# A change to a kernel

A Trainium2 kernel in raw Bass. Each change is traced through the code before it is run; then its result is given, and at the end why.

## The inputs

From the reference program:

~~~python
kernel_name = 'mk_adaln_ffn_d1_seqx_r4_145234'
_drawn_inputs = setup_inputs
def setup_inputs(seed: int=0):
    np.random.seed(seed)
    _w = jnp.asarray
    def _rec_inputs():
        import jax
        import jax.numpy as jnp
        _rk = jax.random.key(seed)
        x = -7.109e-05 + 0.9999 * jax.random.normal(jax.random.fold_in(_rk, 1), (128, 64, 1024), jnp.float32)
        _lenS = 64 - jax.random.randint(jax.random.fold_in(_rk, 7), (128,), 0, max(1, 64 // 4) + 1, jnp.int32)
        _lenS2 = 64 - jax.random.randint(jax.random.fold_in(_rk, 8), (128,), 0, max(1, 64 // 4) + 1, jnp.int32)
        itok_B_0_15 = jax.random.randint(jax.random.fold_in(_rk, 11), (128,), 0, 16, jnp.int32)
        return (x, itok_B_0_15)
    x, itok_B_0_15 = _rec_inputs()
    def _L0_cond_setup():
        import jax, jax.numpy as jnp
        import numpy as np
        NUM_CONDITIONS = 16
        IN_CH = 64
        OUT_CH = 64
        B = 64
        T = 1024
        key = jax.random.key(seed)
        k_x, k_w, k_c = jax.random.split(key, 3)
        x = jax.random.normal(k_x, (B, IN_CH, T), dtype=jnp.float32)
        bound = float(np.sqrt(6.0 / IN_CH))
        weights = jax.random.uniform(k_w, (NUM_CONDITIONS, IN_CH, OUT_CH), dtype=jnp.float32, minval=-bound, maxval=bound)
        condition = jax.random.randint(k_c, (B,), 0, NUM_CONDITIONS, dtype=jnp.int64)
        return {'x': x, 'weights': weights, 'condition': condition}
    _L0_cond_all = _L0_cond_setup()
    _L0_cond_in = {k: v for k, v in _L0_cond_all.items() if k in ('weights',)}
    del _L0_cond_all
    def _L0_ffn_setup():
        import jax, jax.numpy as jnp
        import numpy as np
        C_CLAMP = 0.5
        EPS = 1e-06
        key = jax.random.key(seed)
        ks = jax.random.split(key, 6)
        B_, S, D, O, R, E = (4, 512, 1024, 1024, 16, 8)
        x = jax.random.normal(ks[0], (B_, S, D), dtype=jnp.float32)
        W = jax.random.normal(ks[1], (O, D), dtype=jnp.float32) * (1.0 / np.sqrt(D))
        b = jax.random.normal(ks[2], (O,), dtype=jnp.float32) * 0.01
        A = jax.random.normal(ks[3], (E, D, R), dtype=jnp.float32) * (1.0 / np.sqrt(D))
        Bm = jax.random.normal(ks[4], (E, R, O), dtype=jnp.float32) * (1.0 / np.sqrt(R))
        p_scores = jax.random.uniform(ks[5], (E,), dtype=jnp.float32)
        return {'x': x, 'W': W, 'b': b, 'A': A, 'B': Bm, 'p_scores': p_scores}
    _L0_ffn_all = _L0_ffn_setup()
    _L0_ffn_in = {k: v for k, v in _L0_ffn_all.items() if k in ('W', 'b', 'A', 'B', 'p_scores')}
    del _L0_ffn_all
    return {'x': x, 'itok_B_0_15': itok_B_0_15, 'L0_cond_weights': _L0_cond_in['weights'], 'L0_ffn_W': _L0_ffn_in['W'], 'L0_ffn_b': _L0_ffn_in['b'], 'L0_ffn_A': _L0_ffn_in['A'], 'L0_ffn_B': _L0_ffn_in['B'], 'L0_ffn_p_scores': _L0_ffn_in['p_scores']}
def setup_inputs(seed=0):
    import zlib
    import numpy as np
    out = dict(_drawn_inputs(seed))
    spreads = {}
    factors = {'L0_ffn_b': 8.0}
    for name, (base, spread) in spreads.items():
        noise = np.random.default_rng([zlib.crc32(name.encode()), seed]).standard_normal(out[name].shape)
        drawn = base * np.exp(spread * noise) if base else spread * noise
        out[name] = jnp.asarray(drawn.astype(out[name].dtype))
    for name, factor in factors.items():
        out[name] = (out[name] * factor).astype(out[name].dtype)
    return out
~~~

## The kernel

This version passes the check below. Parts that the changes do not touch are left out, as marked.

~~~python
import concourse.bass as bass
from concourse import mybir
from contextlib import ExitStack
def conditioned_clamped_low_rank_linear_kernel(
    nc: bass.Bass,
    x: bass.AP,
    condition: bass.AP,
    cond_w: bass.AP,
    w: bass.AP,
    b: bass.AP,
    a: bass.AP,
    bm: bass.AP,
    p_scores: bass.AP,
    out: bass.AP,
):
    fp32 = mybir.dt.float32
    fp32r = mybir.dt.float32r
    bf16 = mybir.dt.bfloat16
    i32 = mybir.dt.int32
    ALU = mybir.AluOpType
    ACT = mybir.ActivationFunctionType
    B, C, D = x.shape
    E = cond_w.shape[1]
    _, X, R = a.shape
    P = 128
    PER = P // C
    TILES = B // PER
    PAIRS = TILES // 2
    KC = D // P
    HC = KC // 2
    H = D // 2
    XR = X * R
    WARM = 8
    STEPS = PAIRS // 2
    CLAMP, EPS = 0.5, 1e-6
    W11, W21, W22, T1, T2, T3, T4 = range(7)
    W12 = T4
    W_ORDER = (W11, W12, W21, W22)
    T_ORDER = (T4, T2, T1, T3)
    S1, S2, S3, S4 = range(4)
    S_ORDER = (S2, S3, S1, S4)
    assert (C * PER, XR, H, D % P, TILES % 4) == (P, P, 512, 0, 0) and STEPS >= 3
    x_tiles = x.rearrange("(n q) c t -> n (q c) t", q=PER)
    out_tiles = out.rearrange("(n q) c t -> n (q c) t", q=PER)
    w_blocks = {n: w[h * H:(h + 1) * H, o * H:(o + 1) * H].rearrange("(k p) o -> k p o", p=P)
                for n, h, o in ((W11, 0, 0), (W12, 0, 1), (W21, 1, 0), (W22, 1, 1))}
    ctx = ExitStack()
    with ctx:
        def sb(name, shape, dt):
            return ctx.enter_context(nc.sbuf_tensor(name, shape, dt))
        def pb(name, shape):
            return ctx.enter_context(nc.psum_tensor(name, shape, fp32))
        def sem(name):
            return ctx.enter_context(nc.semaphore(name))
        with ExitStack() as loaded:
            w_hi_raw, w_lo_raw = (loaded.enter_context(nc.sbuf_tensor(name, [P, 7, HC, H], fp32))
                                  for name in ("w_hi_raw", "w_lo_raw"))
            a_lo_raw = loaded.enter_context(nc.sbuf_tensor("a_lo_raw", [P, KC, XR], fp32))
            b_lo_raw = loaded.enter_context(nc.sbuf_tensor("b_lo_raw", [P, D], fp32))
# ... lines 60 to 65 left out
        bias = sb("bias", [P, 3, H], fp32)
        mixer = sb("mixer", [P, 2, P], fp32)
        x_in = sb("x_in", [P, 4, D], fp32)
# ... lines 69 to 76 left out
        z0 = sb("z0", [P, 2, D], fp32)
        z1 = sb("z1", [P, D], fp32)
        squares = sb("squares", [P, D], bf16)
        cond_ids = sb("cond_ids", [1, B], i32)
        stats = sb("stats", [P, 24], fp32)
        half = stats[:, 0:1]
        p_col = stats[:, 1:2]
        table_out = stats[:, 2:3]
        z11_sq, z12_sq = stats[:, 3:4], stats[:, 4:5]
        def stat(n, r):
            return stats[:, 6 + 2 * n + r:7 + 2 * n + r]
        Z_SQ, M_SQ, NORM_Z, NORM_M, TWICE_M, HALF_OVER_M, GAMMA = range(7)
        lo, up_ = slice(0, H), slice(H, D)
        idle = squares[:, lo]
        raw11 = w_hi_raw[:, T1, :, :]
# ... lines 92 to 97 left out
        b_raw = b_lo_raw[:, :]
# ... lines 99 to 102 left out
        m_ps = pb("m_ps", [P, D])
        u_ps = pb("u_ps", [P, H])
        m_last_ps = mix_ps[:, :, :].rearrange("p h n -> p (h n)")
        x_loaded = [sem(f"x_loaded{s}") for s in range(4)]
        mixer_loaded = [sem(f"mixer_loaded{r}") for r in range(2)]
        out0_stored = sem("out0_stored")
        out1_stored = sem("out1_stored")
        w_loaded = {n: [sem(f"w{name}_{k}_loaded") for k in range(HC)]
                    for n, name in ((W11, "11"), (W12, "12"), (W21, "21"), (W22, "22"))}
        ids_loaded = sem("ids_loaded")
        a_loaded = sem("a_loaded")
        bm_loaded = sem("bm_loaded")
        p_loaded = sem("p_loaded")
# ... lines 116 to 118 left out
        mixer_zeroed = sem("mixer_zeroed")
        bias_difference_ready = sem("bias_difference_ready")
# ... lines 121 to 132 left out
        bm_scaled = sem("bm_scaled")
        b_hi_ready = sem("b_hi_ready")
        b_lo_ready = sem("b_lo_ready")
        mix_done = sem("mix_done")
# ... lines 137 to 151 left out
        z12_ready = sem("z12_ready")
        z21_ready = sem("z21_ready")
        z22_ready = sem("z22_ready")
        z11_squared = sem("z11_squared")
        z12_squared = sem("z12_squared")
        z1_squared = sem("z1_squared")
        m_squared = [sem(f"m{r}_squared") for r in range(2)]
        z0_sum_ready = sem("z0_sum_ready")
        norm_z_ready = [sem(f"norm_z{r}_ready") for r in range(2)]
        norm_m_ready = [sem(f"norm_m{r}_ready") for r in range(2)]
        residual0_ready = sem("residual0_ready")
        residual1_ready = sem("residual1_ready")
# ... lines 164 to 166 left out
        m_done = [sem(f"m{r}_done") for r in range(2)]
        twice_m_ready = [sem(f"twice_m{r}_ready") for r in range(2)]
        over_m_ready = [sem(f"over_m{r}_ready") for r in range(2)]
        gamma_ready = [sem(f"gamma{r}_ready") for r in range(2)]
        out0_ready = sem("out0_ready")
        out1_ready = sem("out1_ready")
        def steps(engine, step):
            step(0, True, False)
            with engine.Fori(1, STEPS - 1) as i:
                step(i, False, False)
            step(STEPS - 1, False, True)
        def halves(t, h):
            return 2 * t + h + 1
        def s_count(p, n):
            return 4 * (p - 1) + S_ORDER.index(n) + 1
        def w_count(n, k):
            return HC * W_ORDER.index(n) + k + 1
        def t_count(n, g):
            return 2 * T_ORDER.index(n) + g + 1
        def chunks(operand, g):
            return operand[:, 2 * g:2 * g + 2, :]
        def y_part(tile, r, h):
            return tile[:, h * HC:(h + 1) * HC, r * P:(r + 1) * P]
        def mixed(h):
            return mix_ps[:, h, :].rearrange("p (k n) -> p k n", k=HC)
        def mixed_1(h):
            return m_ps[:, h * H:(h + 1) * H].rearrange("p (k n) -> p k n", k=HC)
        def first_condition(engine, t, q):
            n = t * PER + q
            return engine.value_load(condition.rearrange("(o n) -> o n", o=1)[:, n:n + 1], min_val=0, max_val=E - 1)
        def first_mixer(t, q):
            return mixer[q * C:(q + 1) * C, t, q * C:(q + 1) * C]
        def cond_block(e):
            return cond_w[:, bass.ds(e, 1), :].rearrange("c e d -> c (e d)")
        def s_raw(n):
            return {S1: s14[:, 0, :, :], S4: s14[:, 1, :, :], S2: s23[:, 0, :, :], S3: s23[:, 1, :, :]}[n]
        block = ctx.enter_context(nc.Block())
        @block.sync
        def _(sp):
            def load_mixer(t, r):
                for q in range(PER):
                    e = sp.value_load(cond_ids[0:1, bass.ds(t * PER + q, 1)], min_val=0, max_val=E - 1)
                    sp.dma_start(mixer[q * C:(q + 1) * C, r, q * C:(q + 1) * C],
                                 cond_w[:, bass.ds(e, 1), :].rearrange("c e d -> c (e d)")
                                 ).then_inc(mixer_loaded[r], 16)
            def load_w(n, chunks_of_w=range(HC)):
                for k in chunks_of_w:
                    sp.dma_start(raw[n][:, k, :], w_blocks[n][k]).then_inc(w_loaded[n][k], 16)
            sp.dma_start(x_in[:, 0, :], x_tiles[0]).then_inc(x_loaded[0], 16)
            sp.wait_ge(mixer_zeroed, 1)
            sp.dma_start(first_mixer(0, 0), cond_block(first_condition(sp, 0, 0))).then_inc(mixer_loaded[0], 16)
            sp.dma_start(x_in[:, 1, :], x_tiles[1]).then_inc(x_loaded[1], 16)
            sp.dma_start(first_mixer(1, 0), cond_block(first_condition(sp, 1, 0))).then_inc(mixer_loaded[1], 16)
            load_w(W11, (2, 3))
            load_w(W12)
            sp.dma_start(cond_ids[:, :], condition.rearrange("(o n) -> o n", o=1)).then_inc(ids_loaded, 16)
            load_w(W21)
            sp.dma_start(a_raw, a.rearrange("(k p) e r -> p k (e r)", p=P)).then_inc(a_loaded, 16)
            load_w(W22)
            sp.dma_start(p_col, p_scores.rearrange("(e o) -> e o", o=1).unsqueeze(1)
                         .to_broadcast([X, R, 1])).then_inc(p_loaded, 16)
            sp.dma_start(b_raw, bm.rearrange("e r o -> (e r) o")).then_inc(bm_loaded, 16)
            sp.dma_start(bias[:, 0:2, :], b.rearrange("(o h n) -> o h n", o=1, h=2).to_broadcast([P, 2, H])
                         ).then_inc(bias_loaded, 16)
            for r in range(2):
                sp.dma_start(x_in[:, 2 + r, :], x_tiles[2 + r]).then_inc(x_loaded[2 + r], 16)
            sp.wait_ge(ids_loaded, 16)
            for r in range(2):
                sp.wait_ge(mix_done, halves(r, 1))
                load_mixer(2 + r, r)
            def step(i, first, last):
                for j in range(2):
                    p = 2 * i + j
                    opening, closing = first and j == 0, last and j == 1
                    if opening:
                        continue
                    if not closing:
                        sp.wait_ge(residual1_ready, p)
                        sp.dma_start(x_in[:, 2 * (1 - j) + 1, :], x_tiles[2 * p + 3]
                                     ).then_inc(x_loaded[2 * (1 - j) + 1], 16)
                        sp.wait_ge(mix_done, halves(2 * p + 1, 1))
                        load_mixer(2 * p + 3, 1)
                    sp.wait_ge(out1_ready, p)
                    sp.dma_start(out_tiles[2 * p - 1], z1[:, :]).then_inc(out1_stored, 16)
                    if not closing:
                        sp.wait_ge(residual0_ready, 2 * p)
                        sp.dma_start(x_in[:, 2 * (1 - j), :], x_tiles[2 * p + 2]
                                     ).then_inc(x_loaded[2 * (1 - j)], 16)
                        load_mixer(2 * p + 2, 0)
                    sp.wait_ge(out0_ready, p)
                    sp.dma_start(out_tiles[2 * p - 2], z0[:, 1 - j, :]).then_inc(out0_stored, 16)
            steps(sp, step)
            sp.wait_ge(out1_ready, PAIRS)
            sp.dma_start(out_tiles[TILES - 1], z1[:, :]).then_inc(out1_stored, 16)
            for h, c in enumerate((lo, up_)):
                sp.wait_ge(out0_ready, PAIRS + h)
                sp.dma_start(out_tiles[TILES - 2][:, c], z0[:, 1, c]).then_inc(out0_stored, 16)
            sp.wait_ge(out0_stored, 16 * (PAIRS + 1))
            sp.wait_ge(out1_stored, 16 * PAIRS)
        @block.gpsimd
        def _(pool):
            def make_s1(p):
                pool.wait_ge(s2_made, p)
                nc.gpsimd.tensor_tensor(s14[:, 0, :, :], s23[:, 0, :, :], s14[:, 0, :, :], ALU.add).then_inc(s1_made, 1)
            def make_s4(p):
                pool.wait_ge(s2_made, p)
                nc.gpsimd.tensor_tensor(s14[:, 1, :, :], s14[:, 1, :, :], s23[:, 0, :, :],
                                        ALU.subtract).then_inc(s4_made, 1)
            def residual1(p, slot):
                pool.wait_ge(z1_squared, p + 1)
                nc.gpsimd.tensor_tensor(z1[:, :], z1[:, :], x_in[:, slot, :], ALU.add).then_inc(residual1_ready, 1)
            def residual0(p, par, h):
                cols = slice(h * H, (h + 1) * H)
                pool.wait_ge(z12_squared if h else z11_squared, p + 1)
                nc.gpsimd.tensor_tensor(z0[:, par, cols], z0[:, par, cols], x_in[:, 2 * par, cols],
                                        ALU.add).then_inc(residual0_ready, 1)
            def norm_z0(p):
                pool.wait_ge(z11_squared, p + 1)
                pool.wait_ge(z12_squared, p + 1)
                nc.gpsimd.tensor_tensor(stat(Z_SQ, 0), z11_sq, z12_sq, ALU.add).then_inc(z0_sum_ready, 1)
                pool.wait_ge(z0_sum_ready, p + 1)
                nc.gpsimd.tensor_tensor(stat(NORM_Z, 0), stat(Z_SQ, 0), half, ALU.pow).then_inc(norm_z_ready[0], 1)
            def norm_z1(p):
                pool.wait_ge(z1_squared, p + 1)
                nc.gpsimd.tensor_tensor(stat(NORM_Z, 1), stat(Z_SQ, 1), half, ALU.pow).then_inc(norm_z_ready[1], 1)
            def norm_m(p, r):
                pool.wait_ge(m_squared[r], p + 1)
                nc.gpsimd.tensor_tensor(stat(NORM_M, r), stat(M_SQ, r), half, ALU.pow).then_inc(norm_m_ready[r], 1)
            nc.gpsimd.memset(squares[:, :], 0.0).then_inc(idle_set, 1)
            nc.gpsimd.memset(half, 0.5).then_inc(half_set, 1)
            pool.wait_ge(half_set, 1)
            def step(i, first, last):
                for j in range(2):
                    p = 2 * i + j
                    opening = first and j == 0
                    if first and j == 1:
                        norm_z1(0)
                        norm_m(0, 1)
                        norm_z0(0)
                    elif not opening:
                        norm_z1(p - 1)
                        residual1(p - 1, 2 * (1 - j) + 1)
                        norm_m(p - 1, 1)
                        make_s1(p)
                        norm_z0(p - 1)
                        residual0(p - 1, 1 - j, 1)
                        make_s4(p)
                    if not opening:
                        residual0(p, j, 0)
                        norm_m(p - 1, 0)
            steps(pool, step)
            norm_z1(PAIRS - 1)
            norm_m(PAIRS - 1, 1)
            norm_m(PAIRS - 1, 0)
            norm_z0(PAIRS - 1)
        @block.scalar
        def _(act):
            def split_w(n, chunks_of_w=range(HC)):
                for k in chunks_of_w:
                    act.wait_ge(w_loaded[n][k], 16)
                    nc.scalar.copy(w_hi[:, n, k, :], raw[n][:, k, :]).then_inc(w_hi_ready, 1)
            def split_t(n, g):
                act.wait_ge({T1: t1_made, T2: t2_made, T3: t3_made, T4: t4_made}[n], g + 1)
                if n == T4:
                    act.wait_ge(plain_done, 4)
                elif n == T1:
                    act.wait_ge(w_lo_ready, w_count(W11, HC - 1))
                elif n == T3:
                    act.wait_ge(t_lo_ready, t_count(T4, g))
                nc.scalar.copy(chunks(w_hi[:, n, :, :], g), chunks(raw_t[n], g)).then_inc(t_hi_ready, 1)
            def split_y(t, r, h, source=mixed):
                act.wait_ge(mix_done, halves(t, h))
                nc.scalar.copy(y_part(y_hi, r, h), source(h)).then_inc(y_hi_ready, 1)
            def copy_y(p, h, first):
                if not first:
                    act.wait_ge(s_lo_ready, s_count(p - 1, S4 if h else S1))
                nc.scalar.copy(s14[:, h, :, :], mixed(h)).then_inc(y_copied, 1)
            def split_s(p, n, first=False):
                act.wait_ge({S1: s1_made, S2: s2_made, S3: s3_made, S4: s4_made}[n], p)
                if not first:
                    act.wait_ge(p_done[{S1: 5, S2: 6, S3: 7, S4: 3}[n]], p - 1)
                nc.scalar.copy(s_hi[:, n, :, :], s_raw(n)).then_inc(s_hi_ready, 1)
            def split_u(p, first):
                act.wait_ge(u_done, p + 1)
                if not first:
                    act.wait_ge(m_done[0], p)
                nc.scalar.copy(u_hi[:, :], u_ps[:, 0:2 * P]).then_inc(u_hi_ready, 1)
            def square_z11(p, par, opening):
                act.wait_ge(z11_ready, p + 1)
                if not opening:
                    act.wait_ge(z12_squared, p)
                    act.wait_ge(z0_sum_ready, p)
                nc.scalar.activation(squares[:, lo], z0[:, par, lo], ACT.Square,
                                     accum_out=z11_sq).then_inc(z11_squared, 1)
            def square_z12(p, par, before):
                act.wait_ge(z12_ready, p + 1)
                act.wait_ge(before, p + 1)
                nc.scalar.activation(squares[:, lo], z0[:, par, up_], ACT.Square,
                                     accum_out=z12_sq).then_inc(z12_squared, 1)
            def square_z1(p, opening):
                act.wait_ge(z21_ready, p + 1)
                act.wait_ge(z22_ready, p + 1)
                if opening:
                    act.wait_ge(z11_squared, 1)
                else:
                    act.wait_ge(m_squared[0], p)
                    act.wait_ge(norm_z_ready[1], p)
                nc.scalar.activation(squares[:, :], z1[:, :], ACT.Square,
                                     accum_out=stat(Z_SQ, 1)).then_inc(z1_squared, 1)
            def square_m1(p, opening):
                act.wait_ge(m_done[1], p + 1)
                act.wait_ge(z1_squared, p + 1)
                if not opening:
                    act.wait_ge(norm_m_ready[1], p)
                nc.scalar.activation(squares[:, :], m_ps[:, :], ACT.Square,
                                     accum_out=stat(M_SQ, 1)).then_inc(m_squared[1], 1)
            def square_m0(p, first, after_z11=True):
                act.wait_ge(m_done[0], p + 1)
                if after_z11:
                    act.wait_ge(z11_squared, p + 2)
                else:
                    act.wait_ge(m_squared[1], p + 1)
                if not first:
                    act.wait_ge(norm_m_ready[0], p)
                nc.scalar.activation(squares[:, :], (m_ps[:, :] if after_z11 else m_last_ps), ACT.Square,
                                     accum_out=stat(M_SQ, 0)).then_inc(m_squared[0], 1)
            act.wait_ge(mixer_zeroed, 1)
            act.dma_start(first_mixer(0, 1), cond_block(first_condition(act, 0, 1))).then_inc(mixer_loaded[0], 16)
            for k in range(2):
                act.dma_start(raw11[:, k, :], w_blocks[W11][k]).then_inc(w_loaded[W11][k], 16)
            act.dma_start(first_mixer(1, 1), cond_block(first_condition(act, 1, 1))).then_inc(mixer_loaded[1], 16)
            act.wait_ge(half_set, 1)
            nc.scalar.activation(table_out, half, ACT.Square).then_inc(table_loaded, 1)
            split_y(0, 0, 0)
            split_w(W11, (0,))
            split_y(0, 0, 1)
            split_w(W11, (1, 2, 3))
            for h in range(2):
                split_y(1, 1, h, mixed_1)
            split_w(W12)
            split_w(W21)
            act.wait_ge(a_loaded, 16)
            nc.scalar.copy(a_hi[:, :, :], a_raw).then_inc(a_hi_ready, 1)
            split_w(W22)
            act.wait_ge(bm_scaled, 1)
            nc.scalar.copy(b_hi[:, :], b_raw).then_inc(b_hi_ready, 1)
            square_z11(0, 0, True)
            split_u(0, True)
            for h in range(2):
                split_y(2, 0, h)
                copy_y(1, h, True)
            split_t(T4, 0)
            split_t(T4, 1)
            split_t(T2, 0)
            for h in range(2):
                split_y(3, 1, h)
            split_t(T2, 1)
            square_z1(0, True)
            square_m1(0, True)
            square_z12(0, 0, m_squared[1])
            split_s(1, S2, True)
            split_t(T1, 0)
            split_t(T1, 1)
            split_s(1, S3, True)
            split_t(T3, 0)
            split_t(T3, 1)
            split_s(1, S1, True)
            def step(i, first, last):
                for j in range(2):
# ... lines 436 to 449 left out
                    if not closing:
                        for h in range(2):
                            split_y(2 * p + 2, 0, h)
                            copy_y(p + 1, h, False)
                        for h in range(2):
                            split_y(2 * p + 3, 1, h)
                    square_z1(p, False)
                    square_m1(p, False)
            steps(act, step)
            square_m0(PAIRS - 1, False, False)
            square_z12(PAIRS - 1, 1, m_squared[0])
        @block.vector
        def _(dve):
            def split_w(n, chunks_of_w=range(HC)):
                for k in chunks_of_w:
                    dve.wait_ge(w_hi_ready, w_count(n, k))
                    nc.vector.tensor_tensor(w_lo[:, n, k, :], raw[n][:, k, :], w_hi[:, n, k, :].bitcast(fp32),
                                            ALU.subtract).then_inc(w_lo_ready, 1)
            def make_t3(g):
                nc.vector.tensor_tensor(chunks(raw_t[T3], g), chunks(raw22, g), chunks(raw12, g), ALU.subtract
                                        ).then_inc(t3_made, 1)
            def make_t1(g):
                dve.wait_ge(t3_made, g + 1)
                dve.wait_ge(w_lo_ready, w_count(W12, 2 * g + 1))
                nc.vector.tensor_tensor(chunks(raw_t[T1], g), chunks(raw12, g), chunks(raw11, g), ALU.subtract
                                        ).then_inc(t1_made, 1)
            def make_t2(g):
                dve.wait_ge(t1_made, g + 1)
                dve.wait_ge(w_lo_ready, w_count(W22, 2 * g + 1))
                nc.vector.tensor_tensor(chunks(raw_t[T2], g), chunks(raw22, g), chunks(raw_t[T1], g), ALU.subtract
                                        ).then_inc(t2_made, 1)
            def make_t4(g):
                dve.wait_ge(t2_made, g + 1)
                dve.wait_ge(w_lo_ready, w_count(W21, 2 * g + 1))
                nc.vector.tensor_tensor(chunks(raw_t[T4], g), chunks(raw21, g), chunks(raw_t[T2], g), ALU.subtract
                                        ).then_inc(t4_made, 1)
            def split_t(n, g):
                dve.wait_ge(t_hi_ready, t_count(n, g))
                if n == T2:
                    dve.wait_ge(t4_made, g + 1)
                elif n == T1:
                    dve.wait_ge(t2_made, g + 1)
                nc.vector.tensor_tensor(chunks(w_lo[:, n, :, :], g), chunks(raw_t[n], g),
                                        chunks(w_hi[:, n, :, :], g).bitcast(fp32), ALU.subtract
                                        ).then_inc(t_lo_ready, 1)
            def split_y(p, r, h, opening=False, source=mixed):
                dve.wait_ge(y_hi_ready, halves(2 * p + r, h))
                if r == 0 and not opening:
                    dve.wait_ge(y_copied, 2 * p + h - 1)
                nc.vector.tensor_tensor(y_part(y_lo, r, h), source(h), y_part(y_hi, r, h).bitcast(fp32),
                                        ALU.subtract).then_inc(y_lo_ready, 1)
            def make_s3(p, first):
                dve.wait_ge(y_copied, 2 * p - 1)
                if not first:
                    dve.wait_ge(s_lo_ready, s_count(p - 1, S3))
                nc.vector.tensor_tensor(s23[:, 1, :, :], s14[:, 0, :, :], mixed(0), ALU.subtract).then_inc(s3_made, 1)
            def make_s2(p, first):
                dve.wait_ge(s3_made, p)
                if not first:
                    dve.wait_ge(s1_made, p - 1)
                    dve.wait_ge(s4_made, p - 1)
                nc.vector.tensor_tensor(s23[:, 0, :, :], mixed(1), s23[:, 1, :, :], ALU.subtract).then_inc(s2_made, 1)
            def split_s(p, n):
                dve.wait_ge(s_hi_ready, s_count(p, n))
                nc.vector.tensor_tensor(s_lo[:, n, :, :], s_raw(n), s_hi[:, n, :, :].bitcast(fp32),
                                        ALU.subtract).then_inc(s_lo_ready, 1)
            def split_u(p):
                dve.wait_ge(u_hi_ready, p + 1)
                nc.vector.tensor_tensor(u_lo[:, :], u_ps[:, 0:2 * P], u_hi[:, :].bitcast(fp32),
                                        ALU.subtract).then_inc(u_lo_ready, 1)
            def make_gamma(p, r):
                dve.wait_ge(norm_m_ready[r], p + 1)
                nc.vector.tensor_scalar(stat(TWICE_M, r), stat(NORM_M, r), EPS, 1.0 / CLAMP, ALU.add,
                                        ALU.mult).then_inc(twice_m_ready[r], 1)
                dve.wait_ge(twice_m_ready[r], p + 1)
                nc.vector.reciprocal(stat(HALF_OVER_M, r), stat(TWICE_M, r)).then_inc(over_m_ready[r], 1)
                dve.wait_ge(norm_z_ready[r], p + 1)
                dve.wait_ge(over_m_ready[r], p + 1)
                nc.vector.tensor_scalar(stat(GAMMA, r), stat(NORM_Z, r), stat(HALF_OVER_M, r), 1.0, ALU.mult,
                                        ALU.min).then_inc(gamma_ready[r], 1)
            def add_m0(p, par):
                dve.wait_ge(gamma_ready[0], p + 1)
                dve.wait_ge(residual0_ready, 2 * p + 2)
                nc.vector.scalar_tensor_tensor(out=z0[:, par, :], in0=m_ps[:, :], scalar=stat(GAMMA, 0), in1=z0[:, par, :],
                                               op0=ALU.mult, op1=ALU.add).then_inc(out0_ready, 1)
            def add_m1(p):
                dve.wait_ge(gamma_ready[1], p + 1)
                dve.wait_ge(residual1_ready, p + 1)
                nc.vector.scalar_tensor_tensor(out=z1[:, :], in0=m_ps[:, :], scalar=stat(GAMMA, 1), in1=z1[:, :],
                                               op0=ALU.mult, op1=ALU.add).then_inc(out1_ready, 1)
            def make_u2(p, par):
                dve.wait_ge(p_done[6], p)
                dve.wait_ge(p1_biased, p)
                nc.vector.tensor_tensor(z0[:, par, up_], b_ps[:, :], z0[:, par, up_], ALU.add).then_inc(u2_ready, 1)
            def make_u3(p, par):
                dve.wait_ge(p_done[7], p)
                dve.wait_ge(u2_ready, p)
                nc.vector.tensor_tensor(z1[:, up_], b_ps[:, :], z0[:, par, up_], ALU.add).then_inc(u3_ready, 1)
            def make_z11(p, par):
                dve.wait_ge(p_done[2], p)
                nc.vector.tensor_tensor(z0[:, par, lo], b_ps[:, :], bias[:, 0, :], ALU.add).then_inc(z11_ready, 1)
            def make_z12(p, par):
                dve.wait_ge(p_done[3], p)
                nc.vector.tensor_tensor(z0[:, par, up_], c_ps[:, :], z0[:, par, up_], ALU.add).then_inc(z12_ready, 1)
            def make_z22(p):
                dve.wait_ge(p_done[5], p)
                nc.vector.tensor_tensor(z1[:, up_], c_ps[:, :], z1[:, up_], ALU.add).then_inc(z22_ready, 1)
            def add_p4_bias(p):
                dve.wait_ge(p_done[4], p)
                dve.wait_ge(out1_stored, 16 * p)
                nc.vector.tensor_tensor(z1[:, lo], a_ps[:, :], bias[:, 2, :], ALU.add).then_inc(p4_biased, 1)
            def bias_p1(p, par):
                dve.wait_ge(p_done[1], p)
                nc.vector.tensor_tensor(z0[:, par, up_], b_ps[:, :], bias[:, 1, :], ALU.add).then_inc(p1_biased, 1)
            nc.vector.memset(mixer[:, :, :], 0.0).then_inc(mixer_zeroed, 1)
            split_y(0, 0, 0, True)
            split_w(W11, (0,))
# ... lines 567 to 569 left out
                split_y(0, 1, h, True, mixed_1)
            split_w(W12)
            split_w(W21)
            dve.wait_ge(a_hi_ready, 1)
            nc.vector.tensor_tensor(a_lo[:, :, :], a_raw, a_hi[:, :, :].bitcast(fp32), ALU.subtract).then_inc(a_lo_ready, 1)
            split_w(W22)
            dve.wait_ge(bm_loaded, 16)
            dve.wait_ge(p_loaded, 16)
            nc.vector.tensor_scalar(b_raw, b_raw, p_col, None, ALU.mult).then_inc(bm_scaled, 1)
            make_t3(0)
            make_t3(1)
            dve.wait_ge(bias_loaded, 16)
            dve.wait_ge(plain_done, 5)
            nc.vector.tensor_tensor(z0[:, 0, lo], b_ps[:, :], bias[:, 0, :], ALU.add).then_inc(z11_ready, 1)
            dve.wait_ge(b_hi_ready, 1)
            nc.vector.tensor_tensor(b_lo[:, :], b_raw, b_hi[:, :].bitcast(fp32), ALU.subtract).then_inc(b_lo_ready, 1)
            make_t1(0)
            make_t1(1)
            dve.wait_ge(plain_done, 6)
            nc.vector.tensor_tensor(z1[:, lo], a_ps[:, :], bias[:, 0, :], ALU.add).then_inc(z21_ready, 1)
            make_t2(0)
            make_t2(1)
            split_u(0)
            dve.wait_ge(plain_done, 7)
            nc.vector.tensor_tensor(z0[:, 0, up_], c_ps[:, :], bias[:, 1, :], ALU.add).then_inc(z12_ready, 1)
            make_t4(0)
            for h in range(2):
                split_y(1, 0, h)
            make_t4(1)
            dve.wait_ge(plain_done, 8)
            nc.vector.tensor_tensor(z1[:, up_], m_ps[:, lo], bias[:, 1, :], ALU.add).then_inc(z22_ready, 1)
            split_t(T4, 0)
            split_t(T4, 1)
            split_y(1, 1, 0)
            make_s3(1, True)
            split_y(1, 1, 1)
            make_s2(1, True)
            split_t(T2, 0)
            bias_p1(1, 1)
            dve.wait_ge(z1_squared, 1)
            nc.vector.tensor_tensor(z1[:, :], z1[:, :], x_in[:, 1, :], ALU.add).then_inc(residual1_ready, 1)
            make_gamma(0, 1)
            add_m1(0)
            split_t(T2, 1)
            split_s(1, S2)
            dve.wait_ge(s2_made, 1)
            nc.vector.tensor_tensor(s14[:, 0, :, :], s23[:, 0, :, :], s14[:, 0, :, :], ALU.add).then_inc(s1_made, 1)
            split_t(T1, 0)
            make_z11(1, 1)
            split_t(T1, 1)
            nc.vector.tensor_tensor(bias[:, 2, :], bias[:, 0, :], bias[:, 1, :], ALU.subtract
                                    ).then_inc(bias_difference_ready, 1)
            split_s(1, S3)
            split_s(1, S1)
            nc.vector.tensor_tensor(s14[:, 1, :, :], s14[:, 1, :, :], s23[:, 0, :, :], ALU.subtract).then_inc(s4_made, 1)
            split_t(T3, 0)
            dve.wait_ge(bias_difference_ready, 1)
            add_p4_bias(1)
            dve.wait_ge(z12_squared, 1)
            nc.vector.tensor_tensor(z0[:, 0, :], z0[:, 0, :], x_in[:, 0, :], ALU.add).then_inc(residual0_ready, 2)
            split_t(T3, 1)
            make_u2(1, 1)
            split_s(1, S4)
            def step(i, first, last):
                for j in range(2):
                    p = 2 * i + j
# ... lines 636 to 638 left out
                    if not first:
# ... lines 640 to 642 left out
                        add_m1(p - 1)
                        dve.wait_ge(out0_stored, 16 * (p - 1))
                        bias_p1(p, j)
                        for n in (S3, S1, S4):
# ... lines 647 to 659 left out
                    dve.wait_ge(u3_ready, p)
                    nc.vector.tensor_tensor(z1[:, lo], z1[:, lo], z1[:, up_], ALU.add).then_inc(z21_ready, 1)
                    dve.wait_ge(z21_ready, p + 1)
                    make_z22(p)
                    if not closing:
                        split_y(p + 1, 1, 0)
                        make_s3(p + 1, False)
                        split_y(p + 1, 1, 1)
                        make_s2(p + 1, False)
            steps(dve, step)
            dve.wait_ge(z1_squared, PAIRS)
            nc.vector.tensor_tensor(z1[:, :], z1[:, :], x_in[:, 3, :], ALU.add).then_inc(residual1_ready, 1)
            make_z12(PAIRS - 1, 1)
            make_gamma(PAIRS - 1, 1)
            add_m1(PAIRS - 1)
            dve.wait_ge(z12_squared, PAIRS)
            nc.vector.tensor_tensor(z0[:, 1, up_], z0[:, 1, up_], x_in[:, 2, up_], ALU.add).then_inc(residual0_ready, 1)
            make_gamma(PAIRS - 1, 0)
            dve.wait_ge(gamma_ready[0], PAIRS)
            dve.wait_ge(residual0_ready, 2 * PAIRS)
            for c in (lo, up_):
                nc.vector.scalar_tensor_tensor(out=z0[:, 1, c], in0=m_last_ps[:, c], scalar=stat(GAMMA, 0),
                                               in1=z0[:, 1, c], op0=ALU.mult, op1=ALU.add).then_inc(out0_ready, 1)
        @block.tensor
        def _(pe):
            def mix(r, slot, h, source=mixed):
                for k in range(HC):
                    made = nc.tensor.matmul(source(h)[:, k, :],
                                            x_in[:, slot, (h * HC + k) * P:(h * HC + k + 1) * P],
                                            mixer[:, r, :], start=True, stop=True)
                made.then_inc(mix_done, 1)
            def product(bank, hi, lo_, n, start=True, stop=True, w_arrives=False, group_open=False):
                for k in range(HC):
                    if w_arrives:
# ... lines 694 to 701 left out
                return summed
            def product_y(bank, r, h, n, start=True):
                return product(bank[:, :], y_part(y_hi, r, h), y_part(y_lo, r, h), n, start)
            def product_s(bank, s, n, start=True):
                return product(bank[:, :], s_hi[:, s, :, :], s_lo[:, s, :, :], n, start)
            def plain(bank, r, h, n):
                product(bank, y_part(y_hi, r, h), y_part(y_lo, r, h), n, h == 0, h == 1, r == 0, True
                        ).then_inc(plain_done, 1)
            def y_ready(t, h):
                pe.wait_ge(y_hi_ready, halves(t, h))
                pe.wait_ge(y_lo_ready, halves(t, h))
            def s_ready(p, n):
                pe.wait_ge(s_hi_ready, s_count(p, n))
                pe.wait_ge(s_lo_ready, s_count(p, n))
            def u_ready(p):
                pe.wait_ge(u_hi_ready, p + 1)
                pe.wait_ge(u_lo_ready, p + 1)
            def down():
                for k in range(KC):
                    passes = [(a_hi, y_hi), (a_hi, y_lo), (a_lo, y_hi)]
                    for n, (left, right) in enumerate(passes):
                        summed = nc.tensor.matmul(u_ps[:, 0:2 * P], left[:, k, :], right[:, k, :],
                                                  start=(k == 0 and n == 0), stop=(k == KC - 1 and n == 2))
                summed.then_inc(u_done, 1)
            def up(r, m):
                part = slice(r * P, (r + 1) * P)
                passes = [(u_hi, b_hi), (u_hi, b_lo), (u_lo, b_hi)]
                for n, (left, right) in enumerate(passes):
                    for h in range(2):
                        c = slice(h * H, (h + 1) * H)
                        summed = nc.tensor.matmul(m[:, c], left[:, part], right[:, c], start=(n == 0), stop=(n == 2))
                summed.then_inc(m_done[r], 1)
            def mix_next_0(i, j, p):
                pe.wait_ge(x_loaded[2 * (1 - j)], 16 * (i + j + 1))
                pe.wait_ge(mixer_loaded[0], 16 * PER * (p + 2))
                pe.wait_ge(s3_made, p)
                mix(0, 2 * (1 - j), 0)
                pe.wait_ge(s2_made, p)
                mix(0, 2 * (1 - j), 1)
            def mix_next_1(i, j, p):
                pe.wait_ge(x_loaded[2 * (1 - j) + 1], 16 * (i + j + 1))
                pe.wait_ge(mixer_loaded[1], 16 * PER * (p + 2))
                for h in range(2):
                    pe.wait_ge(y_lo_ready, halves(2 * p + 2, h))
                    mix(1, 2 * (1 - j) + 1, h)
# ... lines 747 to 837 left out
_INS = ['x', 'itok_B_0_15', 'L0_cond_weights', 'L0_ffn_W', 'L0_ffn_b', 'L0_ffn_A', 'L0_ffn_B', 'L0_ffn_p_scores']
def kernel(**inputs):
# ... lines 840 to 849 left out
    for name in _INS:
        a = _np.ascontiguousarray(laid_out[name])
        arrays[f"in_{name}_dram"] = a
        args.append(nc.dram_tensor(f"in_{name}_dram", a.shape, _mybir.dt.from_np(a.dtype), kind="ExternalInput").ap())
    shape = inputs['x'].shape
    args.append(nc.dram_tensor("out_0_dram", shape, _mybir.dt.float32, kind="ExternalOutput").ap())
# ... lines 856 to 859 left out
~~~

## The check

Each version is built for the chip and then run in the instruction-level simulator with its race detector on. The run must end, and the outputs must be finite and agree with the reference within bounds. A version can fail by a data race, a semaphore race, a deadlock, NaN or inf, wrong values, a read of memory that it has not written, or a refusal by the build. The simulator fills memory that was never written with NaN and refuses most reads of bytes that still belong to an earlier tile.

## Change 1, to the kernel above

~~~diff
--- before.py
+++ after.py
@@ -256,13 +256,13 @@
                     sp.wait_ge(out0_ready, p)
                     sp.dma_start(out_tiles[2 * p - 2], z0[:, 1 - j, :]).then_inc(out0_stored, 16)
             steps(sp, step)
-            sp.wait_ge(out1_ready, PAIRS)
-            sp.dma_start(out_tiles[TILES - 1], z1[:, :]).then_inc(out1_stored, 16)
             for h, c in enumerate((lo, up_)):
-                sp.wait_ge(out0_ready, PAIRS + h)
-                sp.dma_start(out_tiles[TILES - 2][:, c], z0[:, 1, c]).then_inc(out0_stored, 16)
+                sp.wait_ge(out1_ready, PAIRS + h)
+                sp.dma_start(out_tiles[TILES - 1][:, c], z1[:, c]).then_inc(out1_stored, 16)
+            sp.wait_ge(out0_ready, PAIRS)
+            sp.dma_start(out_tiles[TILES - 2][:, lo], z0[:, 1, lo]).then_inc(out0_stored, 16)
             sp.wait_ge(out0_stored, 16 * (PAIRS + 1))
-            sp.wait_ge(out1_stored, 16 * PAIRS)
+            sp.wait_ge(out1_stored, 16 * (PAIRS + 1))
         @block.gpsimd
         def _(pool):
             def make_s1(p):
@@ -315,8 +315,8 @@
                         residual0(p, j, 0)
                         norm_m(p - 1, 0)
             steps(pool, step)
+            norm_m(PAIRS - 1, 1)
             norm_z1(PAIRS - 1)
-            norm_m(PAIRS - 1, 1)
             norm_m(PAIRS - 1, 0)
             norm_z0(PAIRS - 1)
         @block.scalar
@@ -380,17 +380,13 @@
                     act.wait_ge(norm_m_ready[1], p)
                 nc.scalar.activation(squares[:, :], m_ps[:, :], ACT.Square,
                                      accum_out=stat(M_SQ, 1)).then_inc(m_squared[1], 1)
-            def square_m0(p, first, after_z11=True):
+            def square_m0(p, first):
                 act.wait_ge(m_done[0], p + 1)
-                if after_z11:
-                    act.wait_ge(z11_squared, p + 2)
-                else:
-                    act.wait_ge(m_squared[1], p + 1)
+                act.wait_ge(z11_squared, p + 2)
                 if not first:
                     act.wait_ge(norm_m_ready[0], p)
-                nc.scalar.activation(squares[:, :], (m_ps[:, :] if after_z11 else m_last_ps), ACT.Square,
+                nc.scalar.activation(squares[:, :], m_ps[:, :], ACT.Square,
                                      accum_out=stat(M_SQ, 0)).then_inc(m_squared[0], 1)
-            act.wait_ge(mixer_zeroed, 1)
             act.dma_start(first_mixer(0, 1), cond_block(first_condition(act, 0, 1))).then_inc(mixer_loaded[0], 16)
             for k in range(2):
                 act.dma_start(raw11[:, k, :], w_blocks[W11][k]).then_inc(w_loaded[W11][k], 16)
@@ -453,11 +449,29 @@
                             copy_y(p + 1, h, False)
                         for h in range(2):
                             split_y(2 * p + 3, 1, h)
-                    square_z1(p, False)
-                    square_m1(p, False)
+                    if not closing:
+                        square_z1(p, False)
+                        square_m1(p, False)
             steps(act, step)
-            square_m0(PAIRS - 1, False, False)
+            act.wait_ge(m_done[1], PAIRS)
+            act.wait_ge(m_squared[0], PAIRS - 1)
+            act.wait_ge(norm_m_ready[1], PAIRS - 1)
+            nc.scalar.activation(squares[:, :], m_ps[:, :], ACT.Square,
+                                 accum_out=stat(M_SQ, 1)).then_inc(m_squared[1], 1)
+            act.wait_ge(z21_ready, PAIRS)
+            act.wait_ge(z22_ready, PAIRS)
+            act.wait_ge(m_squared[1], PAIRS)
+            act.wait_ge(norm_z_ready[1], PAIRS - 1)
+            nc.scalar.activation(squares[:, :], z1[:, :], ACT.Square,
+                                 accum_out=stat(Z_SQ, 1)).then_inc(z1_squared, 1)
+            act.wait_ge(m_done[0], PAIRS)
+            act.wait_ge(z1_squared, PAIRS)
+            act.wait_ge(norm_m_ready[0], PAIRS - 1)
+            nc.scalar.activation(squares[:, :], m_last_ps, ACT.Square,
+                                 accum_out=stat(M_SQ, 0)).then_inc(m_squared[0], 1)
             square_z12(PAIRS - 1, 1, m_squared[0])
+            act.wait_ge(out0_ready, PAIRS + 1)
+            act.dma_start(out_tiles[TILES - 2][:, up_], z0[:, 1, up_]).then_inc(out0_stored, 16)
         @block.vector
         def _(dve):
             def split_w(n, chunks_of_w=range(HC)):
@@ -667,19 +681,27 @@
                         split_y(p + 1, 1, 1)
                         make_s2(p + 1, False)
             steps(dve, step)
+            dve.wait_ge(z21_ready, PAIRS)
+            dve.wait_ge(z22_ready, PAIRS)
+            nc.vector.tensor_tensor(x_in[:, 3, :], z1[:, :], x_in[:, 3, :], ALU.add).then_inc(residual1_ready, 1)
+            make_gamma(PAIRS - 1, 1)
+            def close_1(c):
+                nc.vector.scalar_tensor_tensor(out=z1[:, c], in0=m_ps[:, c], scalar=stat(GAMMA, 1), in1=x_in[:, 3, c],
+                                               op0=ALU.mult, op1=ALU.add).then_inc(out1_ready, 1)
             dve.wait_ge(z1_squared, PAIRS)
-            nc.vector.tensor_tensor(z1[:, :], z1[:, :], x_in[:, 3, :], ALU.add).then_inc(residual1_ready, 1)
+            dve.wait_ge(gamma_ready[1], PAIRS)
+            dve.wait_ge(residual1_ready, PAIRS)
+            close_1(lo)
             make_z12(PAIRS - 1, 1)
-            make_gamma(PAIRS - 1, 1)
-            add_m1(PAIRS - 1)
-            dve.wait_ge(z12_squared, PAIRS)
-            nc.vector.tensor_tensor(z0[:, 1, up_], z0[:, 1, up_], x_in[:, 2, up_], ALU.add).then_inc(residual0_ready, 1)
+            close_1(up_)
+            dve.wait_ge(z12_ready, PAIRS)
+            nc.vector.tensor_tensor(x_in[:, 2, up_], z0[:, 1, up_], x_in[:, 2, up_], ALU.add).then_inc(residual0_ready, 1)
             make_gamma(PAIRS - 1, 0)
             dve.wait_ge(gamma_ready[0], PAIRS)
             dve.wait_ge(residual0_ready, 2 * PAIRS)
-            for c in (lo, up_):
-                nc.vector.scalar_tensor_tensor(out=z0[:, 1, c], in0=m_last_ps[:, c], scalar=stat(GAMMA, 0),
-                                               in1=z0[:, 1, c], op0=ALU.mult, op1=ALU.add).then_inc(out0_ready, 1)
+            for c, x_sum in ((lo, z0[:, 1, lo]), (up_, x_in[:, 2, up_])):
+                nc.vector.scalar_tensor_tensor(out=z0[:, 1, c], in0=m_last_ps[:, c], scalar=stat(GAMMA, 0), in1=x_sum,
+                                               op0=ALU.mult, op1=ALU.add).then_inc(out0_ready, 1)
         @block.tensor
         def _(pe):
             def mix(r, slot, h, source=mixed):
~~~

### Trace

1. Hunks in order.
- SP tail: the last `z1` store splits into `lo` and `up_` halves gated by `out1_ready`. SP keeps only the `lo` half of `z0`. The final wait on `out1_stored` becomes `16 * (PAIRS + 1)`.
- Pool tail: `norm_m(PAIRS - 1, 1)` moves ahead of `norm_z1(PAIRS - 1)`.
- ACT: `square_m0` loses its `after_z11` parameter, and `act.wait_ge(mixer_zeroed, 1)` before the first ACT DMA goes. This touches `mixer` and `mixer_zeroed`.
- ACT loop and tail: `square_z1` and `square_m1` are skipped in the closing trip. The tail then squares m1, z1, m0 and z12 and issues a store of `z0[:, 1, up_]`.
- DVE tail: residual sums go into `x_in[:, 3, :]` and `x_in[:, 2, up_]`. `close_1(lo)`, `make_z12` and `close_1(up_)` are interleaved, and the last out0 pair takes new addends.

2. Store counts. In the loop, SP skips p = 0 and stores `z1` once for each p = 1 .. PAIRS-1, so PAIRS-1 times. Two half stores make PAIRS+1, which agrees with `16 * (PAIRS + 1)`. For `z0`, PAIRS-1 loop stores, one SP half and one ACT half also make PAIRS+1. SP waits for that total, so the ACT store is covered at the end.

3. Ready counts. `add_m1` runs for pairs 0 .. PAIRS-2, giving PAIRS-1. `close_1(lo)` raises `out1_ready` to PAIRS and `close_1(up_)` to PAIRS+1, matching SP's `PAIRS + h`. For `out0_ready`, PAIRS-1 earlier increments are followed by `lo` at PAIRS (SP) and `up_` at PAIRS+1 (ACT). Each store waits for its own half.

4. Pool order. Does `norm_m` before `norm_z1` create a cycle? `norm_m(PAIRS-1, 1)` waits for `m_squared[1]` at PAIRS, which the new ACT tail raises first, from `m_done[1]`. `norm_z1` then waits for `z1_squared`, raised second. The reorder follows ACT's new order, and neither needs the other in reverse.

5. ACT tail and `squares`. The m1 square waits for `m_squared[0]` at PAIRS-1, the wait the removed `square_z1` carried, and for `norm_m_ready[1]` at PAIRS-1 before overwriting `stat(M_SQ, 1)`. The z1 square waits for `m_squared[1]` at PAIRS and `norm_z_ready[1]` at PAIRS-1. The m0 square waits for `z1_squared` at PAIRS, and z12 for `m_squared[0]` at PAIRS. Each write of `squares` waits for the preceding one in this chain. ACT lines inside the loop are left out, so their position is not judged.

6. Now the removed start wait, which is separate from the tail. What did it order? DVE's first printed instruction is `nc.vector.memset(mixer[:, :, :], 0.0).then_inc(mixer_zeroed, 1)`, writing all 128 partitions of both slots. ACT now opens with
`act.dma_start(first_mixer(0, 1), cond_block(first_condition(act, 0, 1))).then_inc(mixer_loaded[0], 16)`.
With C = 64, `first_mixer(0, 1)` is `mixer[64:128, 0, 64:128]`, bytes inside the memset. A later ACT DMA writes `mixer[64:128, 1, 64:128]`, also inside it.

7. Could something else order these? SP's `sp.wait_ge(mixer_zeroed, 1)` stands only on SP's queue and guards `first_mixer(0, 0)` and `(1, 0)`. The overview page of the Trainium skill says the engines run in parallel with their own instruction streams and meet only through semaphores, so SP's wait gives ACT nothing. `first_condition` on ACT loads an index from `condition` in DRAM, with no wait on DVE. Between that and the DMA there is no wait at all.

8. Is there an ordering the other way, the memset waiting for the DMA? The memset is followed by `split_y(0, 0, 0, True)` and preceded by no printed wait. It does not wait for `mixer_loaded[0]`. So neither direction is ordered.

9. Does a later wait on ACT help? `act.wait_ge(half_set, 1)` comes after all four ACT DMAs, and `half_set` is raised by Pool, not DVE. The second mixer DMA follows two loads of `raw11` chunks whose issue waits for nothing either. Both ACT mixer DMAs are therefore unordered with the memset. PE waits for `mixer_loaded` later, but that orders the read, not the two writes among themselves.

10. What would the bytes hold? If the memset lands last, condition 1 of the first tiles is multiplied by zeros and the output is wrong. If it lands first, the values are right. The indirect load and DMA latency (around 0.6 µs to the first byte on HWDGE, per the Trainium skill's DMA page) probably put the DMA after the memset, so values may well survive. The overlap remains unordered on any schedule.

11. DVE tail. The `x_in[:, 3, :]` write follows `z21_ready` and `z22_ready` at PAIRS, and these sums depend on products of the last pair, hence on the mix that read the slot, so no PE read remains. `close_1(lo)` overwrites `z1` after `z1_squared` at PAIRS, `gamma_ready[1]` and `residual1_ready`. `close_1(up_)` follows in the same queue under those waits.

12. `x_in[:, 2, up_]` is written after `z12_ready`; Pool's `residual0(PAIRS-1, 1, 0)` reads only the `lo` columns of that slot. `z0[:, 1, up_]` is overwritten only after `gamma_ready[0]`, which goes through `norm_z0` and so `z12_squared`. Residual count: 2 from DVE, PAIRS-2 upper and PAIRS-1 lower from Pool, 1 from the tail, in all 2*PAIRS, as waited for.

13. Could moving `make_z12` behind `close_1(lo)` deadlock, should PE's last `up` wait for `z12_ready`? PE's closing lines are left out, so nothing is claimed.

14. Weighing. The tail rewrite closes wherever its lines are printed. The fault is at the start: two ACT DMAs into `mixer` no longer wait for the DVE memset of the same bytes, while nothing else orders them. It is met first, before any matmul that reads `mixer`, and exists on every schedule; wrong values are only a possible consequence. The forecast is a data race on `mixer`.

Verdict before the run: it fails with a data race (chance of passing: 4 in 100).

### Result

The version failed with a data race.

~~~text
RaceCondition: Single-core race (core 0)
WRITE(mixer) without proper synchronization with prior op WRITE(mixer) which is DVE instruction #1, but this WRITE is only synchronized with DVE instructions through #0. The current op is SDMA packets on HWDGE queue of Activation (qActDynamicHW) engines 0,1,2,3,4,5,6,7,8,9,10,11,12,13,14,15 (#0 on engine 0).
Prior Instruction I-1111 : DVE Memset out=[dt.float32@mixer_set:[[256, 128], [1, 256]]] mode=Const constant=0  update:S[mixer_zeroed]++1
Current Instruction I-709 : ACT DMACopy out=[dt.float32@mixer_set+16448:[[256, 64], [1, 64]], R64[Activation_bcreg0_lo:Activation_bcreg0_hi]] in=[dt.float32@in_L0_cond_weights_dram_set:R[Activation_tmp_707][[1024, 64], [1, 64]], R64[Activation_bcreg0_lo:Activation_bcreg0_hi]] queue=qActDynamicHW mode=Copy oob_is_err=True cce_op=AluOpType.bypass single_packet=False ant_dge_precooked=False  update:S[mixer_loaded0]+=16
~~~

## Trying a fix

Step 6 found this fault. The message's current op, ACT's DMACopy with `update:S[mixer_loaded0]+=16`, is the `first_mixer(0, 1)` load; its prior op is DVE instruction #1, the Memset that raises `mixer_zeroed`. The repair has to put ACT's wait for that count back before its first mixer DMA.

~~~diff
--- before.py
+++ after.py
@@ -388,4 +388,5 @@
                 nc.scalar.activation(squares[:, :], m_ps[:, :], ACT.Square,
                                      accum_out=stat(M_SQ, 0)).then_inc(m_squared[0], 1)
+            act.wait_ge(mixer_zeroed, 1)
             act.dma_start(first_mixer(0, 1), cond_block(first_condition(act, 0, 1))).then_inc(mixer_loaded[0], 16)
             for k in range(2):
~~~

The wait stands before both ACT mixer DMAs in ACT's queue, so each follows the memset. DVE's memset has no printed wait before it, so no cycle arises. The remaining risk is a second fault in the rewritten tail that the first one hid: `square_z1` and `square_m1` are replaced there, and PE's closing lines are left out. The printed counts and the chain over `squares` close, so passing is likely. Chance of passing: 85 in 100.

The patched version passed the check.

The run confirms that the restored wait closes the race and that the rewritten tail passes with it; the patched version was not run on a chip. The patch cures the fault. It gives up one part of the change, ACT's opening DMAs starting before the memset. As far as the printed lines show, the two `raw11` loads need no such order: moved ahead of the wait and of both mixer DMAs, they would keep their early start. Part of the SBUF allocation is left out, and that order is not run.

## Why change 1 failed

The rule that decides the case is in the Trainium skill's architecture overview: engines synchronise only through semaphores, and unsynchronised access to the same memory is a real hazard. Before the change, ACT's own wait, standing ahead of its first DMA, protected both mixer slots.

A chip is therefore exposed too: a late memset would zero the weights that ACT's DMAs had already written. DMA latency likely hides this; not run.

The trace in hindsight. The forecast was right. Steps 6 to 8 decided it, and they hold. Step 1 is wrong in one detail: of the last `out0_ready` pair only the `up_` half takes a new addend, `x_in[:, 2, up_]`; the `lo` half still adds `z0[:, 1, lo]`. Recounted: four ACT DMAs precede the `half_set` wait; `residual0_ready` reaches 2 + (PAIRS-2) + (PAIRS-1) + 1 = 2 × PAIRS. Step 3's count of `add_m1`, step 5's order against the loop and step 11's claim that the mix has finished reading rest partly on left-out lines. Step 13's doubt about a deadlock is settled by the run: the patched version keeps this tail unchanged and passed. Step 9's second race, in slot 1, is not named by the message; it follows from the code, was not run on its own, and the restored wait guards it too.

To carry over. When a wait is deleted from one engine, check every access that the engine then makes, by DMA or by compute, against the other engine's accesses that the wait ordered, here a memset of the same bytes: the same wait on a third engine's queue orders only that queue, unless a later semaphore carries the order on.
